# A change to a kernel

A Trainium2 kernel in Tile for eight cores. Each change is traced through the code before it is run; then its result is given, and at the end why.

## The inputs

From the reference program:

~~~python
kernel_name = 'mk_early_fusion_d1_tok_img768_r4_259458'
~~~

The reference program's inputs, by name, type and shape, before any split over the cores:

~~~text
x: bfloat16 [8, 3, 224, 224]
txt: bfloat16 [8, 128, 192]
L0_tok_w: bfloat16 [192, 768]
L0_tok_b: bfloat16 [192]
L0_tok_cls_token: bfloat16 [1, 1, 192]
L0_tok_pos_embedding: bfloat16 [1, 730, 192]
L0_attn_W1: bfloat16 [192, 384]
L0_attn_b1: bfloat16 [384]
L0_attn_W2: bfloat16 [192, 384]
L0_attn_b2: bfloat16 [384]
L0_attn_conv_w: bfloat16 [384, 1, 4]
L0_attn_conv_b: bfloat16 [384]
L0_attn_Wf: bfloat16 [384, 192]
L0_attn_bf: bfloat16 [192]
L0_attn_A: bfloat16 [384, 16]
L0_attn_WB: bfloat16 [384, 16]
L0_attn_bB: bfloat16 [16]
L0_attn_WC: bfloat16 [384, 16]
L0_attn_bC: bfloat16 [16]
L0_attn_WD: bfloat16 [384, 384]
L0_attn_bD: bfloat16 [384]
L0_attn_Dvec: bfloat16 [384]
L0_ffn_phi: bfloat16 [192, 64, 1]
L0_ffn_scale: bfloat16 [1]
L0_ffn_w1: bfloat16 [64, 192, 768]
L0_ffn_b1: bfloat16 [64, 768]
L0_ffn_w2: bfloat16 [64, 768, 192]
L0_ffn_b2: bfloat16 [64, 192]
~~~

## The kernel

This version passes the check below.

~~~python
import concourse.bass as bass
import concourse.tile as tile
from concourse import mybir
from concourse.libnrt import PhysicalAddress, get_dma_mask_from_physical, logical_to_physical_core_id
BF = mybir.dt.bfloat16
F32 = mybir.dt.float32
ACTF = mybir.ActivationFunctionType
OP = mybir.AluOpType
AX = mybir.AxisListType
ET = mybir.EngineType
RG = [list(range(8))]
ALL8 = ("core_a", "core_b", "hbm")
T = 858
D = 192
H = 384
NE = 64
EL = 8
FH = 768
TP = 896
TA = 512
ROWS = (128, 128, 128, 128, 128, 128, 90)
def input_shard_spec():
    return {
        "x": (ALL8, None, None, None),
        "txt": (ALL8, None, None),
        "L0_ffn_w1": (ALL8, None, None),
        "L0_ffn_b1": (ALL8, None),
        "L0_ffn_w2": (ALL8, None, None),
        "L0_ffn_b2": (ALL8, None),
    }
def to_pa(arm, rank):
    logical = arm.logical - arm.logical % 8 + rank
    return PhysicalAddress.from_phys(logical_to_physical_core_id(logical, arm.node_id_4), node_id=arm.node_id_4)
def kernel(tc, ins, outs):
    nc = tc.nc
    with (
        tc.sbuf_pool(name="c", bufs=1) as cp,
        tc.sbuf_pool(name="w", bufs=6) as wp,
        tc.psum_pool(name="ps", bufs=1) as pp,
        nc.allow_low_precision(reason="bf16 activations"),
        tc.manual_schedule(engines={ET.PE, ET.DVE, ET.Activation, ET.Pool, ET.SP}),
    ):
        body(tc, nc, ins, outs[0], cp, wp, pp)
def tok(ap, j):
    if j < 4:
        return ap[:, j:TA:4]
    if j < 6:
        return ap[:, TA + j - 4 : 768 : 2]
    return ap[:, 768:T]
def body(tc, nc, ins, out, cp, wp, pp):
    V, S, G, PE = nc.vector, nc.scalar, nc.gpsimd, nc.tensor
    PSB = {"t": 3, "s": 3, "x": 2}
    ones = cp.tile([128, 128], BF, name="ones")
    V.memset(ones[:], 1.0)
    def ps(tag, dt=F32, fill=0):
        t = pp.tile([128, 512], F32, name="ps_" + tag, tag=tag, bufs=PSB[tag])
        for _ in range(fill):
            PE.matmul(t[:, 0:128], lhsT=ones[:], rhs=ones[:], start=True, stop=True)
        return t[:].bitcast(BF) if dt == BF else t[:]
    def row(ap):
        return ap.rearrange("(o d) -> o d", o=1)
    x_sb = cp.tile([84, 8, 224], BF, name="x_sb")
    tw = cp.tile([96, 2, 768], BF, name="tw")
    P = cp.tile([128, 7, D], BF, name="P")
    clsr = cp.tile([1, 2, D], BF, name="clsr")
    tokb = cp.tile([128, D], BF, name="tokb")
    cwb = cp.tile([128, H, 4], BF, name="cwb")
    cols = cp.tile([128, 3, 3], BF, name="cols")
    cw4 = cp.tile([128, 3, 4], BF, name="cw4")
    W1a = cp.tile([128, H], BF, name="W1a")
    W1b = cp.tile([128, H], BF, name="W1b")
    W2a = cp.tile([128, H], BF, name="W2a")
    W2b = cp.tile([128, H], BF, name="W2b")
    WfX = cp.tile([128, 3, 256], BF, name="WfX")
    bfb = cp.tile([128, D], BF, name="bfb")
    bfc = cp.tile([128, 2], BF, name="bfc")
    phA = cp.tile([128, NE], BF, name="phA")
    phB = cp.tile([64, NE], BF, name="phB")
    scl = cp.tile([128, 1], BF, name="scl")
    w1e = cp.tile([97, EL, 2, FH], BF, name="w1e")
    w2e = cp.tile([128, EL, 6 * D], BF, name="w2e")
    b2r = cp.tile([1, EL, D], BF, name="b2r")
    pos = ins["L0_tok_pos_embedding"]
    txt = ins["txt"]
    col = lambda n: ins[n].rearrange("(k p) -> p k", p=128)
    phi = ins["L0_ffn_phi"].rearrange("d n o -> d (n o)")
    W1, W2, bf = ins["L0_attn_W1"], ins["L0_attn_W2"], ins["L0_attn_bf"]
    nc.sync.dma_start(out=x_sb[:], in_=ins["x"][0].rearrange("c (y i) w -> (c y) i w", i=8))
    nc.scalar.dma_start(out=tw[:], in_=ins["L0_tok_w"].rearrange("(k p) f -> p k f", p=96))
    tiny = cp.tile([1, 8], F32, name="tiny")
    V.memset(tiny[:], 1.0)
    S.sqrt(tiny[:, 6:7], tiny[:, 7:8])
    ident = cp.tile([128, 128], BF, name="ident")
    G.memset(ident[:], 0.0)
    G.affine_select(
        out=ident[:], in_=ident[:], compare_op=OP.not_equal, fill=1.0, base=0,
        pattern=[[-1, 128]], channel_multiplier=1,
    )
    V.memset(P[:, 4:7, :], 0.0)
    nc.sync.dma_start(out=P[:, 0:4, :], in_=pos[0, 0:512, :].rearrange("(p a) d -> p a d", a=4))
    nc.sync.dma_start(out=phA[:], in_=phi[0:128])
    nc.sync.dma_start(out=cwb[:], in_=ins["L0_attn_conv_w"].rearrange("(u c) o k -> u (c o) k", u=1).broadcast_to([128, H, 4]))
    nc.sync.dma_start(out=P[0:96, 4:6, :], in_=pos[0, 512:704, :].rearrange("(p a) d -> p a d", a=2))
    nc.sync.dma_start(out=P[96:109, 4:6, :], in_=pos[0, 704:730, :].rearrange("(p a) d -> p a d", a=2))
    nc.sync.dma_start(out=WfX[:, :, 0:D], in_=ins["L0_attn_Wf"].rearrange("(k p) f -> p k f", p=128))
    nc.sync.dma_start(out=W1a[:], in_=W1[0:128])
    nc.sync.dma_start(out=W1b[0:64], in_=W1[128:192])
    nc.sync.dma_start(out=W1b[64:128], in_=W1[128:192])
    nc.sync.dma_start(out=W2a[:], in_=W2[0:128])
    nc.sync.dma_start(out=W2b[0:64], in_=W2[128:192])
    nc.sync.dma_start(out=W2b[64:128], in_=W2[128:192])
    for i, n in enumerate(("L0_attn_conv_b", "L0_attn_b1", "L0_attn_b2")):
        nc.sync.dma_start(out=cols[:, i, :], in_=col(n))
    nc.sync.dma_start(out=cw4[:], in_=ins["L0_attn_conv_w"].rearrange("(m p) o k -> p m (o k)", p=128))
    nc.sync.dma_start(out=bfb[:], in_=row(bf).broadcast_to([128, D]))
    nc.gpsimd.dma_start(out=tokb[:], in_=row(ins["L0_tok_b"]).broadcast_to([128, D]))
    nc.gpsimd.dma_start(out=phB[:], in_=phi[128:192])
    nc.gpsimd.dma_start(out=clsr[:, 0, :], in_=ins["L0_tok_cls_token"][0])
    nc.gpsimd.dma_start(out=clsr[:, 1, :], in_=pos[0, 0:1, :])
    nc.gpsimd.dma_start(out=P[0:90, 6, :], in_=txt[0, 38:128, :])
    nc.gpsimd.dma_start(out=P[109:112, 4:6, :], in_=txt[0, 0:6, :].rearrange("(p a) d -> p a d", a=2))
    nc.gpsimd.dma_start(out=P[112:128, 4:6, :], in_=txt[0, 6:38, :].rearrange("(p a) d -> p a d", a=2))
    nc.gpsimd.dma_start(out=scl[:], in_=row(ins["L0_ffn_scale"]).broadcast_to([128, 1]))
    nc.sync.dma_start(out=bfc[:, 0:1], in_=bf[0:128].rearrange("(p o) -> p o", o=1))
    nc.sync.dma_start(out=bfc[0:64, 1:2], in_=bf[128:192].rearrange("(p o) -> p o", o=1))
    for q in range(2):
        es = slice(q * 4, q * 4 + 4)
        nc.sync.dma_start(
            out=w1e[0:96, es].rearrange("p e k f -> p (e k) f"),
            in_=ins["L0_ffn_w1"][es].rearrange("e (k p) f -> p (e k) f", p=96),
        )
        nc.sync.dma_start(
            out=w2e[:, es], in_=ins["L0_ffn_w2"][es].rearrange("e (p c) d -> p e (c d)", p=128)
        )
        if q == 0:
            nc.sync.dma_start(out=w1e[96:97, :, 1, :], in_=ins["L0_ffn_b1"].rearrange("(o e) f -> o e f", o=1))
            nc.sync.dma_start(out=b2r[:], in_=ins["L0_ffn_b2"].rearrange("(o e) d -> o e d", o=1))
    mhalf = cp.tile([128, 7], F32, name="mhalf")
    V.memset(mhalf[:], -0.5)
    xA = cp.tile([128, 3 + T], BF, name="xA")
    xB = cp.tile([128, 3 + T], BF, name="xB")
    V.memset(xA[:, 0:3], 0.0)
    V.memset(xB[:, 0:3], 0.0)
    agT = cp.tile([128, 3, TP], BF, name="agT")
    V.memset(agT[:, :, T:], 0.0)
    xr = cp.tile([97, 2, 32, EL], BF, name="xr")
    V.memset(xr[:], 0.0)
    V.memset(xr[96:97, 1, :, :], 1.0)
    h1b = cp.tile([128, 7, 256], BF, name="h1b")
    V.memset(h1b[:, 6, D:], 0.0)
    PT = cp.tile([128, 3, 1 + 28 * 27], BF, name="PT")
    V.memset(PT[:, :, 0:1], 0.0)
    xb = cp.tile([84, 28, 64], BF, name="xb")
    for lo, hi, eng in ((0, 10, V.tensor_copy), (18, 28, S.copy), (10, 18, V.tensor_copy)):
        eng(
            out=xb[:, lo:hi, :].bitcast(F32).rearrange("p b (i j) -> p b i j", i=8),
            in_=x_sb[:].bitcast(F32)[:, :, lo * 4 : hi * 4].rearrange("p i (b j) -> p b i j", j=4),
        )
    twb = cp.tile([96, 2, 6, 128], BF, name="twb")
    for k in range(2):
        (V.tensor_copy, S.copy)[k](
            out=twb[:, k].bitcast(F32).rearrange("p q (x i j) -> p q i x j", x=2, i=8),
            in_=tw[:, k].bitcast(F32).rearrange("p (q i x j) -> p q i x j", q=6, i=8, x=2),
        )
    sqA = cp.tile([128, NE], BF, name="sqA")
    sqB = cp.tile([64, NE], BF, name="sqB")
    G.tensor_tensor(out=sqA[:], in0=phA[:], in1=phA[:], op=OP.mult)
    G.tensor_tensor(out=sqB[:], in0=phB[:], in1=phB[:], op=OP.mult)
    crow = cp.tile([1, D], F32, name="crow")
    G.tensor_tensor(out=crow[:], in0=clsr[:, 0, :], in1=clsr[:, 1, :], op=OP.add)
    W1cA = cp.tile([128, 4, H], BF, name="W1cA")
    W1cB = cp.tile([128, 2, H], BF, name="W1cB")
    cwv = cwb[:].rearrange("p c k -> p k c")
    cwT = cp.tile([128, 4, 128], BF, name="cwT")
    PTv = PT[:, :, 1:].rearrange("p c (y b) -> p c y b", y=28)
    twT = cp.tile([128, 6, D], BF, name="twT")
    def tw_tr(h, eng):
        pt = ps("t", BF)
        for q in range(3):
            for k in range(2):
                PE.transpose(
                    pt[:, q * D + k * 96 : q * D + k * 96 + 96], twb[:, k, h * 3 + q, :], ident[0:96, 0:96]
                )
        eng(out=twT[:, h * 3 : h * 3 + 3, :], in_=pt[:, 0 : 3 * D].rearrange("p (q d) -> p q d", q=3))
    for g, (lo, hi, tag, eng) in enumerate(
        ((0, 9, "s", V.tensor_copy), (9, 18, "s", S.copy), (18, 23, "s", V.tensor_copy), (23, 27, "x", S.copy))
    ):
        pt = ps(tag, BF, fill=25 if g == 0 else 0)
        for bx in range(lo, hi):
            q = bx - lo
            PE.transpose(
                pt[:, q * 84 : q * 84 + 84], xb[:, bx : bx + 2, :].rearrange("p b f -> p (b f)"), ident[0:84, 0:84]
            )
        eng(
            out=PTv[:, :, :, lo:hi],
            in_=pt[:, 0 : (hi - lo) * 84].rearrange("p (b c y) -> p c y b", b=hi - lo, c=3),
        )
    tw_tr(0, V.tensor_copy)
    tw_tr(1, S.copy)
    h1 = cp.tile([128, 7, D], BF, name="h1")
    st = cp.tile([128, 7, 6], F32, name="st")
    mv = cp.tile([128, 7, 2], F32, name="mv")
    rs = cp.tile([128, 7], F32, name="rs")
    sd = cp.tile([128, 7], F32, name="sd")
    xn = cp.tile([128, 7, D], BF, name="xn")
    hp = {}
    def s1_mm(j, fill=0):
        pt = ps("s" if j == 3 else "t", fill=fill)[:, 0:D]
        m = (128, 128, 128, 128, 109, 109, 0)[j]
        base, step = (j, 4) if j < 4 else (TA + j - 4, 2)
        if m < 128:
            PE.matmul(pt, lhsT=ident[:], rhs=P[:, j, :], start=True, stop=(j == 6))
        for c in range(3 if m else 0):
            for dy in range(2):
                s0 = base + dy * 27
                PE.matmul(
                    pt[0:m], lhsT=PT[:, c, s0 : s0 + step * (m - 1) + 1 : step], rhs=twT[:, c * 2 + dy, :],
                    start=(m == 128 and c == 0 and dy == 0), stop=(m < 128 and c == 2 and dy == 1),
                )
        if m == 128:
            PE.matmul(pt, lhsT=ident[:], rhs=P[:, j, :], start=False, stop=True)
        hp[j] = pt
    def s1_st(*js):
        for j in js:
            if j < 4:
                V.bn_stats(st[:, j, :], hp[j])
                S.copy(out=h1[:, j, :], in_=hp[j])
            else:
                V.bn_stats(st[:, j, :], h1[:, j, :])
        for j in js:
            V.bn_aggr(mv[:, j, :], st[:, j, :])
    def s1_rs(lo, hi):
        V.tensor_scalar(out=rs[:, lo:hi], in0=mv[:, lo:hi, 1], scalar1=1e-5, scalar2=None, op0=OP.add)
        G.tensor_tensor(out=rs[:, lo:hi], in0=rs[:, lo:hi], in1=mhalf[:, lo:hi], op=OP.pow)
    def s1_rs_sqrt(lo, hi, meanwhile):
        V.tensor_scalar(out=rs[:, lo:hi], in0=mv[:, lo:hi, 1], scalar1=1e-5, scalar2=None, op0=OP.add)
        S.sqrt(rs[:, lo:hi], rs[:, lo:hi])
        if meanwhile:
            meanwhile()
        V.reciprocal(rs[:, lo:hi], rs[:, lo:hi])
    def s1_hb(b):
        n = 2 if b < 3 else 1
        sl = slice(2 * b, 2 * b + n)
        G.tensor_tensor(
            out=h1b[:, sl, 0:D], in0=h1[:, sl, :], in1=bfb[:].unsqueeze(1).broadcast_to([128, n, D]), op=OP.add
        )
    def s1_norm(j):
        V.tensor_scalar(
            out=xn[:, j, :], in0=h1[:, j, :], scalar1=mv[:, j, 0:1],
            scalar2=rs[:, j : j + 1], op0=OP.subtract, op1=OP.mult,
        )
    def s1_tr(lo, hi, fill=0):
        pa, pb = ps("x", BF, fill), ps("s", BF)
        for j in range(lo, hi):
            c = slice((j - lo) * 128, (j - lo + 1) * 128)
            PE.transpose(pa[:, c], xn[:, j, 0:128], ident[:])
        for j in range(lo, hi):
            c = slice((j - lo) * 128, (j - lo + 1) * 128)
            PE.transpose(pb[0:64, c], xn[:, j, 128:192], ident[:])
        pc = pb[0:64]
        if lo == 0:
            pc = ps("s")[64:128]
            for j in range(4):
                PE.matmul(
                    pc[:, j * 128 : (j + 1) * 128], lhsT=xn[:, j, 128:192], rhs=ident[:], start=(j == 0), stop=(j == 3),
                    tile_position=(0, 64),
                )
        for l, h in ((lo, hi),) if lo == 0 else ((4, 6), (6, 7)):
            t0, n = ((0, 512), None, (512, 256), (768, 90))[l // 2]
            a = h - l
            s0 = (l - lo) * 128
            f = lambda ap: ap[:, s0 : s0 + n].rearrange("p (a q) -> p a q", a=a)
            w = lambda ap, c: ap[:, c + t0 : c + t0 + n].rearrange("p (q a) -> p a q", a=a)
            V.tensor_copy(out=w(xA, 3), in_=f(pa))
            (V.tensor_copy if lo else S.copy)(out=w(xB[0:64], 3), in_=f(pb[0:64]))
            V.tensor_copy(out=w(xB[64:128], 2), in_=f(pc))
    cbt = cp.tile([128, 3], F32, name="cbt")
    b2c = cp.tile([128, 3], F32, name="b2c")
    nb1 = cp.tile([128, 3], F32, name="nb1")
    cw3 = cp.tile([128, 3, 3], F32, name="cw3")
    cv = cp.tile([128, 3, 3], BF, name="cv")
    def conv_w(eng, h0, h1):
        n, hs_ = h1 - h0, slice(h0, h1)
        cw = cwv[:, :, hs_] if eng is G else cwT[:]
        b = lambda w, k: w[:, hs_].unsqueeze(1).broadcast_to([w.shape[0], k, n])
        eng.tensor_tensor(out=W1cA[:, :, hs_], in0=cw, in1=b(W1a[:], 4), op=OP.mult)
        for lo in (0, 64):
            eng.tensor_tensor(
                out=W1cB[lo : lo + 64, :, hs_], in0=cw[lo : lo + 64, lo // 64 : 4 : 2], in1=b(W1b[lo : lo + 64], 2),
                op=OP.mult,
            )
    def conv_bias():
        G.tensor_scalar(out=nb1[:], in0=cols[:, 1, :], scalar1=-1.0, scalar2=None, op0=OP.mult)
        G.tensor_copy(out=cw3[:, 2, :], in_=cw4[:, :, 0])
        G.tensor_tensor(out=cw3[:, 1, :], in0=cw3[:, 2, :], in1=cw4[:, :, 1], op=OP.add)
        G.tensor_tensor(out=cw3[:, 0, :], in0=cw3[:, 1, :], in1=cw4[:, :, 2], op=OP.add)
        G.tensor_tensor(
            out=cv[:].rearrange("p m t -> p t m"), in0=cw3[:], in1=nb1[:].unsqueeze(1).broadcast_to([128, 3, 3]),
            op=OP.mult,
        )
    def conv_cbt():
        G.tensor_tensor(out=cbt[:], in0=cw3[:, 0, :], in1=cw4[:, :, 3], op=OP.add)
        G.tensor_tensor(out=cbt[:], in0=cbt[:], in1=cols[:, 1, :], op=OP.mult)
        G.tensor_tensor(out=cbt[:], in0=cbt[:], in1=cols[:, 0, :], op=OP.add)
    def conv_cols():
        G.tensor_copy(out=cwc[:], in_=cw4[:])
        G.tensor_copy(out=b2c[:], in_=cols[:, 2, :])
    cwc = cp.tile([128, 3, 4], F32, name="cwc")
    gs, act_in = {}, {}
    def s2_mm(items, c0, c1):
        items = [(w, m, tag, c0 - (back[0] if back else 0)) for w, m, tag, *back in items]
        pt = [ps(it[2]) for it in items]
        for p, (w, m, _, c) in zip(pt, items):
            PE.matmul(
                p[:, 0 : c1 - c], lhsT=w[0][:, m * 128 : m * 128 + 128], rhs=xA[:, 3 + c : 3 + c1], start=True, stop=False
            )
        for i, (p, (w, m, _, c)) in enumerate(zip(pt, items)):
            r, o = slice(64 * i, 64 * i + 64), 3 - i
            PE.matmul(
                p[:, 0 : c1 - c], lhsT=w[1][r, m * 128 : m * 128 + 128], rhs=xB[r, o + c : o + c1],
                start=False, stop=True,
            )
        return pt
    A_W, G_W = (W1a, W1b), (W2a, W2b)
    def s2_gsilu(m, p, c0, c1):
        gs[m] = wp.tile([128, 512], BF, name="g_sb")
        S.activation(gs[m][:, 0 : c1 - c0], p[:, 0 : c1 - c0], ACTF.Silu, bias=b2c[:, m : m + 1])
    def s2_g(ms, c0, c1, tag):
        for m, p in zip(ms, s2_mm([(G_W, m, tag) for m in ms], c0, c1)):
            s2_gsilu(m, p, c0, c1)
    as_ = {}
    def s2_silu(m, c0, c1, src):
        as_[m] = wp.tile([128, 512], BF, name="a_sb")
        S.activation(as_[m][:, 0 : c1 - c0], src, ACTF.Silu, bias=cbt[:, m : m + 1])
    def s2_mul(m, c0, c1, eng=V):
        n = c1 - c0
        eng.tensor_tensor(out=agT[:, m, c0:c1], in0=as_[m][:, 0:n], in1=gs[m][:, 0:n], op=OP.mult)
    def s2_a(m, c0, c1, later=False):
        n = c1 - c0
        ms = slice(m * 128, m * 128 + 128)
        pa = ps("s")
        for tap in range(4):
            PE.matmul(
                pa[:, 0:n], lhsT=W1cA[:, tap, ms], rhs=xA[:, c0 + tap : c1 + tap], start=(tap == 0), stop=False
            )
        if c0 == 0:
            PE.matmul(pa[:, 0:3], lhsT=ident[:], rhs=cv[:, m, :], start=False, stop=False)
        for i in range(2):
            PE.matmul(
                pa[:, 0:n], lhsT=W1cB[:, i, ms], rhs=xB[:, c0 + 2 * i : c1 + 2 * i], start=False, stop=(i == 1)
            )
        s2_silu(m, c0, c1, pa[:, 0:n])
        if not later:
            s2_mul(m, c0, c1)
    up, ca = {}, {}
    def s2_u_act(m, i):
        ca.setdefault(m, []).append(cp.tile([128, TA], BF, name=f"ca{m}{i}"))
        sh = 1 - i
        S.activation(ca[m][i][:, sh:], up[m][:, 0 : TA - sh], ACTF.Copy, scale=cwc[:, m, 2 + i : 3 + i])
    def s2_u_dve(m, i):
        t, tap = ca[m][i], 1 - i
        sh = 3 - tap
        if i == 0:
            V.tensor_copy(out=t[:, 0:1], in_=cv[:, m, 0:1])
        else:
            V.tensor_tensor(out=t[:, 1:3], in0=t[:, 1:3], in1=cv[:, m, 1:3], op=OP.add)
        V.scalar_tensor_tensor(
            out=t[:, sh:], in0=up[m][:, 0 : TA - sh], scalar=cwc[:, m, tap : tap + 1], in1=t[:, sh:],
            op0=OP.mult, op1=OP.add,
        )
        if i == 1:
            a, b = ca[m]
            V.tensor_tensor(out=a[:], in0=a[:], in1=b[:], op=OP.add)
    phcA = cp.tile([128, NE], BF, name="phcA")
    phcB = cp.tile([64, NE], BF, name="phcB")
    rn = cp.tile([128, NE], F32, name="rn")
    pm = cp.tile([128, NE], F32, name="pm")
    pn_ = []
    def phi_prep():
        pn = ps("x")
        pn_.append(pn)
        for i, (o, r) in enumerate(((0, sqA), (NE, phA), (0, sqB), (NE, phB))):
            PE.matmul(pn[:, o : o + NE], lhsT=ones[0 : r.shape[0], 0:128], rhs=r[:], start=(i == 0), stop=(i == 3))
        V.tensor_scalar(out=rn[:], in0=pn[:, 0:NE], scalar1=1e-24, scalar2=None, op0=OP.max)
        S.sqrt(rn[:], rn[:])
    def phi_pm():
        S.activation(pm[:], pn_[0][:, NE : 2 * NE], ACTF.Copy, scale=-1.0 / D)
    def phi_mean():
        for w, p, k in ((phcA, phA, 128), (phcB, phB, 64)):
            G.tensor_tensor(out=w[:], in0=pm[0:k], in1=p[:], op=OP.add)
    def phi_inv(h):
        V.reciprocal(rn[:, h * 32 : h * 32 + 32], rn[:, h * 32 : h * 32 + 32])
    def phi_scale():
        G.tensor_scalar(out=rn[:], in0=rn[:], scalar1=scl[:], scalar2=None, op0=OP.mult)
        for w, k in ((phcA, 128), (phcB, 64)):
            G.tensor_tensor(out=w[:], in0=w[:], in1=rn[0:k], op=OP.mult)
    WfTA = cp.tile([128, H], BF, name="WfTA")
    WfTB = cp.tile([64, H], BF, name="WfTB")
    bfp = cp.tile([128, NE], F32, name="bfp")
    wfp = []
    def wf_tr(k):
        if not wfp:
            pa = ps("x", BF)
            wfp.extend((pa, pa[:, 512:1024]))
        d0, d1 = ((0, 128), (128, 192))[k]
        for m in range(3):
            PE.transpose(wfp[k][0 : d1 - d0, m * 128 : m * 128 + 128], WfX[:, m, d0:d1], ident[:])
    def wf_phi():
        pw = ps("x")
        for k, (w, b, ph) in enumerate(((WfTA, bfc[:, 0:1], phcA), (WfTB, bfc[0:64, 1:2], phcB))):
            for m in range(4):
                l = w[:, m * 128 : m * 128 + 128] if m < 3 else b.broadcast_to([b.shape[0], 128])
                PE.matmul(
                    pw[:, m * NE : m * NE + NE], lhsT=l, rhs=ph[:], start=(k == 0 and m == 0), stop=(k == 1 and m == 3)
                )
        wfp.append(pw)
    def wf_phi_out():
        pw = wfp[2]
        o = pw[:, 3 * NE : 4 * NE]
        V.tensor_copy(out=WfX[:, :, D:], in_=pw[:, 0 : 3 * NE].rearrange("p (m e) -> p m e", m=3))
        V.tensor_copy(out=bfp[:], in_=o)
    def u1(lo, hi):
        pu = ps("x")
        for k, (x, ph) in enumerate(((xA, phcA), (xB[0:64], phcB))):
            js = range(4) if lo == 0 else (4, 6, 5)
            for j in js:
                o = pu[0 : ROWS[j], (j - lo) * NE : (j - lo + 1) * NE]
                PE.matmul(
                    o, lhsT=tok(x[:, 3:], j), rhs=ph[:], start=(k == 0 and j == lo), stop=(k == 1 and j == js[-1])
                )
        for j in range(lo, hi):
            k = ROWS[j]
            V.scalar_tensor_tensor(
                out=h1b[0:k, j, D:], in0=pu[0:k, (j - lo) * NE : (j - lo + 1) * NE], scalar=sd[0:k, j : j + 1],
                in1=bfp[0:k], op0=OP.mult, op1=OP.add,
            )
    h2 = cp.tile([128, 7, D], BF, name="h2")
    st2 = cp.tile([128, 7, 6], F32, name="st2")
    mv2 = cp.tile([128, 7, 2], F32, name="mv2")
    s2t = cp.tile([128, 7], F32, name="s2t")
    q2 = cp.tile([128, 7], F32, name="q2")
    xn2 = cp.tile([128, 7, D + 1], BF, name="xn2")
    G.memset(xn2[:, :, D:], 1.0)
    L = cp.tile([128, 7, NE], BF, name="L")
    h2p = {}
    def s3_mm(j, ms):
        if ms[0] == 0:
            h2p[j] = ps({2: "s", 3: "x"}.get(j, "t"))[:, 0:256]
        pt = h2p[j]
        for m in ms:
            l = tok(agT[:, m], j) if j < 6 else agT[:, m, 768:TP]
            PE.matmul(pt, lhsT=l, rhs=WfX[:, m, :], start=(m == 0), stop=(m == 2 and j >= 4))
        if j < 4:
            s3_h1(j, True)
    def s3_h1(j, stop):
        PE.matmul(h2p[j], lhsT=ident[:], rhs=h1b[:, j, :], start=False, stop=stop)
    def s3_stat(lo, hi):
        js = slice(lo, hi)
        for j in range(lo, hi):
            V.bn_stats(st2[:, j, :], h2p[j][:, 0:D])
            S.copy(out=h2[:, j, :], in_=h2p[j][:, 0:D])
        for j in range(lo, hi):
            V.bn_aggr(mv2[:, j, :], st2[:, j, :])
        V.tensor_scalar(
            out=q2[:, js], in0=mv2[:, js, 1], scalar1=float(D), scalar2=1e-24 * 1e-5, op0=OP.mult, op1=OP.max
        )
        G.tensor_tensor(out=s2t[:, js], in0=q2[:, js], in1=mhalf[:, js], op=OP.pow)
    def s3_L(j, act=False):
        if act:
            S.activation(L[:, j, :], h2p[j][:, D:], ACTF.Copy, scale=s2t[:, j : j + 1])
            return
        V.tensor_scalar(out=L[:, j, :], in0=h2p[j][:, D:], scalar1=s2t[:, j : j + 1], scalar2=None, op0=OP.mult)
    def s3_norm(j, eng=V):
        eng.tensor_scalar(
            out=xn2[:, j, 0:D], in0=h2[:, j, :], scalar1=mv2[:, j, 0:1], scalar2=s2t[:, j : j + 1],
            op0=OP.subtract, op1=OP.mult,
        )
    neg = cp.tile([NE, 512], BF, name="neg")
    nmx = cp.tile([NE, 2], F32, name="nmx")
    nmb = cp.tile([NE, 2], BF, name="nmb")
    ff = cp.tile([NE, 1], F32, name="ff")
    G.memset(L[:, 6, :], 0.0)
    dk = cp.tile([128, 7, NE], BF, name="dk")
    xsE = cp.tile([NE, D + 1], BF, name="xsE")
    GR = ((0, 4), (4, 7))
    LT = {}
    def lt(g, fill=0):
        lo, hi = GR[g]
        pt = LT[g] = ps("x", BF, fill)
        for j in range(lo, hi):
            k = ROWS[j]
            PE.transpose(pt[0:NE, (j - lo) * 128 : (j - lo) * 128 + k], L[0:k, j, :], ident[0:k, 0:k])
    def lt_n(g):
        return sum(ROWS[j] for j in range(*GR[g]))
    def lt_max(g):
        src = LT[g][0:NE, 0 : lt_n(g)]
        if g == 0:
            V.tensor_reduce(out=nmb[:, 0:1], in_=src, axis=AX.X, op=OP.max, negate=True)
        else:
            V.tensor_scalar(
                out=neg[:, 0 : lt_n(g)], in0=src, scalar1=-1.0, scalar2=nmx[:, 0:1], op0=OP.mult, op1=OP.min,
                accum_out=nmb[:, 1:2],
            )
    def lt_nmx(g):
        V.tensor_copy(out=nmx[:, g : g + 1], in_=nmb[:, g : g + 1])
    EL_ = {}
    def e_mm(g):
        lo, hi = GR[g]
        if g not in EL_:
            EL_[g] = ps("s")[:, 0 : (hi - lo) * NE]
            PE.matmul(EL_[g], lhsT=ident[:], rhs=L[:, lo:hi, :].rearrange("p j n -> p (j n)"), start=True, stop=False)
            return
        PE.matmul(
            EL_[g], lhsT=nmb[:, g : g + 1].broadcast_to([NE, 128]),
            rhs=ident[0:NE, 0:NE].unsqueeze(1).broadcast_to([NE, hi - lo, NE]), start=False, stop=True,
        )
    def e_exp(g):
        lo, hi = GR[g]
        S.activation(dk[:, lo:hi, :].rearrange("p j n -> p (j n)"), EL_[g], ACTF.Exp)
    def disp2a(fill=0):
        px = ps("s", fill=fill)
        for j in range(4):
            PE.matmul(px[0:NE, 0 : D + 1], lhsT=dk[:, j, :], rhs=xn2[:, j, :], start=(j == 0), stop=(j == 3))
        return px
    def disp2b(fill=0):
        px = ps("s", fill=fill)
        for i, (j, k) in enumerate(((4, 128), (5, 128), (6, 90), (None, NE))):
            for q in (0, 1):
                l, r = (xn2[0:k, j, :], dk[0:k, j, :]) if i < 3 else (xsE[:], ident[0:NE, 0:NE])
                PE.matmul(
                    px[0:97, q * NE : (q + 1) * NE], lhsT=l[:, q * 96 : q * 96 + 97], rhs=r,
                    start=(i == 0 and q == 0), stop=(i == 3 and q == 1),
                )
        return px
    cm = cp.tile([128, 7], F32, name="cm")
    ce = cp.tile([128, 7, NE], F32, name="ce")
    cs = cp.tile([128, 7], F32, name="cs")
    cn = cp.tile([128, 7, NE], BF, name="cn")
    cT = cp.tile([NE, TP], BF, name="cT")
    def b7(ap, g):
        lo, hi = GR[g]
        return ap[:, lo:hi].unsqueeze(2).broadcast_to([128, hi - lo, NE])
    def comb_max(lo, hi):
        V.reduce_max(cm[:, lo:hi], L[:, lo:hi, :], axis=AX.X)
    def comb_sub(g):
        js = slice(*GR[g])
        G.tensor_tensor(out=ce[:, js, :], in0=L[:, js, :], in1=b7(cm, g), op=OP.subtract)
    def comb_exp(g):
        js = slice(*GR[g])
        S.activation(ce[:, js, :], ce[:, js, :], ACTF.Exp)
    def comb2(g, eng):
        js = slice(*GR[g])
        V.reduce_sum(cs[:, js], ce[:, js, :], axis=AX.X)
        V.reciprocal(cs[:, js], cs[:, js])
        eng.tensor_tensor(out=cn[:, js, :], in0=ce[:, js, :], in1=b7(cs, g), op=OP.mult)
    def comb_tr(g, eng, bank):
        lo, hi = GR[g]
        pt = bank.bitcast(BF)
        for j in range(lo, hi):
            PE.transpose(pt[0:NE, (j - lo) * 128 : (j - lo + 1) * 128], cn[:, j, :], ident[:])
        eng(out=cT[:, lo * 128 : hi * 128], in_=pt[0:NE, 0 : (hi - lo) * 128])
    phi_prep()
    def p_add(a, b, k):
        V.tensor_tensor(
            out=P[0:k, a:b, :], in0=P[0:k, a:b, :], in1=tokb[0:k].unsqueeze(1).broadcast_to([k, b - a, D]), op=OP.add
        )
    p_add(0, 4, 128)
    p_add(4, 6, 109)
    phi_inv(0)
    phi_inv(1)
    phi_pm()
    phi_mean()
    S.copy(out=cwT[:], in_=cwv[:, :, 256:384])
    for j in range(4):
        s1_mm(j)
    S.copy(out=hp[0][0:1], in_=crow[:])
    s1_st(0, 1)
    s1_rs(0, 2)
    phi_scale()
    s1_st(2, 3)
    wf_tr(0)
    wf_tr(1)
    s1_mm(4)
    s1_mm(5)
    s1_mm(6)
    S.copy(out=WfTA[:], in_=wfp[0][:, 0:H])
    s1_rs_sqrt(2, 4, lambda: (s1_norm(0), s1_norm(1)))
    S.activation(tiny[:, 0:1], tiny[:, 1:2], ACTF.Silu)
    for j in range(4, 7):
        S.copy(out=h1[:, j, :], in_=hp[j])
    s1_norm(2)
    s1_norm(3)
    V.tensor_copy(out=WfTB[:], in_=wfp[1][0:64, 0:H])
    conv_cols()
    conv_w(G, 0, 128)
    s1_tr(0, 4)
    wf_phi()
    s1_st(4, 5, 6)
    conv_bias()
    s1_rs(4, 7)
    conv_cbt()
    wf_phi_out()
    conv_w(V, 256, 384)
    up[1], g1 = s2_mm([(A_W, 1, "t"), (G_W, 1, "t")], 0, TA)
    s2_u_act(1, 0)
    s2_u_act(1, 1)
    s2_gsilu(1, g1, 0, TA)
    s2_g((0, 2), 0, TA, "s")
    for j in range(4, 7):
        s1_norm(j)
    s2_a(0, 0, TA, later=True)
    s2_u_dve(1, 0)
    s1_tr(4, 7)
    s2_u_dve(1, 1)
    s1_hb(0)
    s1_hb(1)
    s1_hb(2)
    s1_hb(3)
    s2_mul(0, 0, TA, G)
    ya = cp.tile([NE, D], BF, name="ya")
    ys = cp.tile([8, EL, D], BF, name="ys")
    y = cp.tile([128, 8, D], BF, name="y")
    NB = (1, 2, 2, 2)
    P3 = ((0, 4, 128, 0, 4), (4, 6, 128, TA, 2), (6, 8, 45, 768, 2))
    P4 = ((0, 2, 128, 0, 4), (2, 4, 128, 2, 4)) + P3[1:]
    PIECES = (P3, P4, P3, P3)
    yr = [
        [cp.tile([pc[2], nb, pc[1] - pc[0], D], BF, name=f"yr{g}_{i}") for i, pc in enumerate(PIECES[g])]
        for g, nb in enumerate(NB)
    ]
    yall = [t for g in yr for t in g]
    fl = lambda ap: ap.rearrange("p a d -> p (a d)")
    with tc.collective(replica_groups=RG, shared_outs=[xr[:, :, 0:8, :], ya[:]] + [t[:] for t in yall], sems=15) as cc:
        V.reciprocal(sd[:], rs[:])
        s2_a(2, 0, TA)
        ub, g1 = s2_mm([(A_W, 1, "t", 3), (G_W, 1, "t")], TA, T)
        cb = [cp.tile([128, T - TA], BF, name=f"cb{i}") for i in range(2)]
        for i in range(2):
            S.activation(cb[i][:], ub[:, 2 + i : 2 + i + T - TA], ACTF.Copy, scale=cwc[:, 1, 2 + i : 3 + i])
        s2_silu(1, 0, TA, ca[1][0][:])
        for i in range(2):
            V.scalar_tensor_tensor(
                out=cb[i][:], in0=ub[:, 1 - i : 1 - i + T - TA], scalar=cwc[:, 1, 1 - i : 2 - i], in1=cb[i][:],
                op0=OP.mult, op1=OP.add,
            )
        G.tensor_tensor(out=cb[0][:], in0=cb[0][:], in1=cb[1][:], op=OP.add)
        s2_mul(1, 0, TA)
        s2_gsilu(1, g1, TA, T)
        s2_g((0, 2), TA, T, "s")
        s2_a(0, TA, T, later=True)
        u1(0, 4)
        s2_mul(0, TA, T)
        for j in range(4):
            s3_mm(j, (0, 1, 2))
        s2_silu(1, TA, T, cb[0][:])
        s2_mul(1, TA, T, G)
        s3_stat(0, 2)
        s3_stat(2, 4)
        nb2 = cp.tile([128, 4], F32, name="nb2")
        G.tensor_tensor(out=nb2[:], in0=mv2[:, 0:4, 0], in1=s2t[:, 0:4], op=OP.mult)
        G.tensor_scalar(out=nb2[:], in0=nb2[:], scalar1=-1.0, scalar2=None, op0=OP.mult)
        def s3_norm_act(j):
            S.activation(
                xn2[:, j, 0:D], h2[:, j, :], ACTF.Identity, scale=s2t[:, j : j + 1], bias=nb2[:, j : j + 1]
            )
        s3_L(0, act=True)
        s3_L(1, act=True)
        u1(4, 7)
        s2_a(2, TA, T)
        s3_L(2, act=True)
        s3_L(3, act=True)
        s3_norm(0, G)
        S.activation(tiny[:, 2:3], tiny[:, 3:4], ACTF.Exp)
        for j in range(4, 7):
            s3_mm(j, (0, 1))
        for j in range(4, 7):
            s3_h1(j, False)
        for j in range(4, 7):
            s3_mm(j, (2,))
        s3_norm(1)
        comb_max(0, 2)
        s3_stat(4, 5)
        s3_stat(5, 7)
        s3_norm_act(2)
        s3_norm_act(3)
        lt(0)
        e_mm(0)
        lt_max(0)
        s3_L(4)
        comb_max(2, 4)
        comb_sub(0)
        s3_L(5)
        s3_L(6, act=True)
        ps("s", fill=24)
        e_mm(0)
        e_exp(0)
        comb_exp(0)
        s3_norm(4, G)
        lt_nmx(0)
        s3_norm(5)
        ps("s", fill=3)
        lt(1)
        e_mm(1)
        lt_max(1)
        lt_nmx(1)
        px0 = disp2a()
        e_mm(1)
        ps("s", fill=6)
        S.activation(ff[:], nmx[:, 0:1], ACTF.Exp, bias=nmx[:, 1:2], scale=-1.0)
        e_exp(1)
        s3_norm(6)
        V.tensor_scalar(out=xsE[:], in0=px0[0:NE, 0 : D + 1], scalar1=ff[:], scalar2=None, op0=OP.mult)
        comb_max(4, 7)
        comb_sub(1)
        comb_exp(1)
        S.activation(tiny[:, 4:5], tiny[:, 5:6], ACTF.Gelu)
        xsT = cp.tile([97, 2, NE], BF, name="xsT")
        px = disp2b()
        V.tensor_copy(out=xsT[:], in_=px[0:97, 0 : 2 * NE].rearrange("p (k n) -> p k n", k=2))
        inc = cc.remote_dma_broadcast_einops(
            xr[:, :, 0:8, :], xsT[:], remote_sem=cc.sems[0], rearrange="R p k (S e) -> S p k R e"
        )
        cc.wait_inc(cc.sems[0], inc, acquire=[xr[:, :, 0:8, :]])
        def y_lhs(s):
            if s < 6:
                return ident[:], cT[:, s * 128 : (s + 1) * 128], h2[:, s, :]
            return ident[0:90, s - 6 : 90 : 2], cT[:, 768 + s - 6 : T : 2], h2[0:90, 6, :]
        yp = {}
        def y_pre(b):
            yp[b] = ps("t" if b < 3 else "x")
            for i in range(2):
                l, _, r = y_lhs(2 * b + i)
                PE.matmul(yp[b][0 : l.shape[1], i * D : i * D + D], lhsT=l, rhs=r, start=(i == 0), stop=False)
        hs = cp.tile([128, 2, 6, 128], BF, name="hs")
        hT = cp.tile([128, EL, 6, 8], BF, name="hT")
        rt = cp.tile([128, 2], F32, name="rt")
        def l1_sum():
            pt = ps("x")
            for q in range(2):
                for e4 in range(4):
                    PE.matmul(
                        pt[e4 * 32 : e4 * 32 + 32, q : q + 1], lhsT=xr[:, 1, :, q * 4 + e4], rhs=ident[0:97, 96:97],
                        start=(q == 0), stop=(q == 1), tile_position=(0, e4 * 32),
                    )
            V.reciprocal(rt[:], pt[:, 0:2])
        def l1(q, h):
            pt = ps("t")
            for k in range(2):
                for e4 in range(4):
                    e, pr = q * 4 + e4, 96 + k
                    PE.matmul(
                        pt[e4 * 32 : e4 * 32 + 32, 0:384],
                        lhsT=xr[0:pr, k, :, e],
                        rhs=w1e[0:pr, e, k, :].rearrange("k (p c) -> k c p", c=6)[:, 3 * h : 3 * h + 3, :],
                        start=(k == 0), stop=(k == 1), tile_position=(0, e4 * 32),
                    )
            S.activation(
                hs[:, q, 3 * h : 3 * h + 3, :].rearrange("p c f -> p (c f)"), pt[:, 0:384], ACTF.Gelu,
                scale=rt[:, q : q + 1],
            )
        def l1_tr(q, h):
            pt = ps("x" if (q, h) == (0, 0) else "t", BF)
            for i in range(3):
                PE.transpose(pt[:, i * 128 : i * 128 + 128], hs[:, q, 3 * h + i, :], ident[:])
            V.tensor_copy(
                out=hT[:, 4 * q : 4 * q + 4, 3 * h : 3 * h + 3, :].rearrange("p e c b -> p c e b"),
                in_=pt[:, 0:384].rearrange("p (c e b) -> p c e b", c=3, e=4)[:, :, :, 0:8],
            )
        py = {}
        def l2(q, cs_):
            for c in cs_:
                for e4 in range(4):
                    e = q * 4 + e4
                    PE.matmul(
                        py[q][e4 % 2][e4 * 32 : e4 * 32 + 8, 0:D],
                        lhsT=ones[0:1, 0:8] if c == 6 else hT[:, e, c, :],
                        rhs=b2r[:, e, :] if c == 6 else w2e[:, e, c * D : (c + 1) * D],
                        start=(c == 6), stop=(c == 5), tile_position=(0, e4 * 32),
                    )
        def ys_out(q):
            for e4 in range(4):
                e = q * 4 + e4
                (V.tensor_copy if e4 % 2 else S.copy)(out=ys[:, e, :], in_=py[q][e4 % 2][e4 * 32 : e4 * 32 + 8, 0:D])
        py[0] = (ps("s"), ps("s"))
        comb2(0, V)
        comb2(1, V)
        l2(0, (6,))
        ps("t", fill=16)
        py[1] = (ps("s"), ps("x"))
        l2(1, (6,))
        l1_sum()
        l1(0, 0)
        l1(0, 1)
        l1(1, 0)
        l1(1, 1)
        l1_tr(0, 0)
        l1_tr(0, 1)
        l1_tr(1, 0)
        l2(0, (0, 1, 2))
        l1_tr(1, 1)
        l2(0, (3, 4, 5))
        ys_out(0)
        l2(1, (0, 1, 2, 3, 4, 5))
        ys_out(1)
        comb_tr(0, S.copy, ps("s"))
        comb_tr(1, V.tensor_copy, ps("s"))
        inc = cc.remote_dma_broadcast_einops(
            ya[:], ys[:], remote_sem=cc.sems[1], rearrange="R S e d -> S (R e) d"
        )
        cc.wait_inc(cc.sems[1], inc, acquire=[ya[:]])
        for b in range(4):
            y_pre(b)
        for b in range(4):
            k = 128 if b < 3 else 45
            for i in range(2):
                _, l, _ = y_lhs(2 * b + i)
                PE.matmul(yp[b][0:k, i * D : i * D + D], lhsT=l, rhs=ya[:], start=False, stop=(i == 1))
            (S.copy if b % 2 else V.tensor_copy)(
                out=y[0:k, 2 * b : 2 * b + 2, :], in_=yp[b][0:k, 0 : 2 * D].rearrange("p (a d) -> p a d", a=2)
            )
        def store(b0, nb, piece, src, eng=nc.sync):
            lo, hi, k, t0, step = piece
            base, a = (0, t0) if step == 4 else (t0, 0)
            dst = out[b0 : b0 + nb, base : base + k * step, :].rearrange("b (p a) d -> p b a d", a=step)
            eng.dma_start(
                out=dst[:, :, a : a + hi - lo, :].rearrange("p b a d -> p b (a d)"),
                in_=src.rearrange("p b a d -> p b (a d)"),
            )
        def runs(ranks):
            got = []
            for slot, r in enumerate(ranks):
                if got and got[-1][0] + got[-1][2] == r:
                    got[-1][2] += 1
                else:
                    got.append([r, slot, 1])
            return got
        for arm in tc.SwitchCoreId([ET.Pool, ET.SP, ET.Activation]):
            rank = arm.logical % 8
            pas = [to_pa(arm, r) for r in range(8)]
            root = pas[0]
            eng = [p.pnc // 2 for p in pas]
            paths = [[r for r in range(1, 8) if eng[r] == e] for e in (eng[0], 3 - eng[0], eng[0] ^ 1, 3 - (eng[0] ^ 1))]
            mask = [get_dma_mask_from_physical(pas[r].phys, root.phys) if r else 0 for r in range(8)]
            kinds = [(ranks, PIECES[g], yr[g], cc.sems[(2, 5, 9, 12)[g] :]) for g, ranks in enumerate(paths)]
            if rank:
                for ranks, pieces, bufs, sems in kinds:
                    if rank in ranks:
                        for (lo, hi, k, _, _), buf, sem in zip(pieces, bufs, sems):
                            cc.remote_dma(
                                fl(buf[:, ranks.index(rank)]), fl(y[0:k, lo:hi, :]), remote_sem=sem,
                                pid=root.pnc, routing_id=root.rid, dma_engine_mask=mask[rank],
                            )
            else:
                cc.wait_entry_barrier(synchronizes=[yr[0][0][:]])
                for ranks, pieces, bufs, sems in kinds:
                    for buf, sem in zip(bufs, sems):
                        cc.wait_inc(sem, sum(bin(mask[r]).count("1") for r in ranks), acquire=[buf[:]])
                for i, piece in enumerate(P3):
                    lo, hi, k, _, _ = piece
                    store(0, 1, piece, y[0:k, lo:hi, :].unsqueeze(1), nc.scalar if i else nc.sync)
                order = [(0, 0), (1, 0), (0, 1), (1, 1), (0, 2), (1, 2), (1, 3)]
                for g, i in order + [(g, i) for i in range(3) for g in (2, 3)]:
                    for r, slot, n in runs(paths[g]):
                        store(r, n, PIECES[g][i], yr[g][i][:, slot : slot + n], nc.scalar if g == 0 and i else nc.sync)
~~~

## The check

Each version is built for the chip and then run in the instruction-level simulator with its race detector on. The run must end, and the outputs must be finite and agree with the reference within bounds. A version can fail by a data race, a semaphore race, a deadlock, NaN or inf, wrong values, a read of memory that it has not written, or a refusal by the build. The simulator fills memory that was never written with NaN and refuses most reads of bytes that still belong to an earlier tile. Tile gives a tile its slot at its first write; tiles of one tag take their slots in the order in which the code first writes them, while other ready work may be reordered; a deadlock over slots is found when the kernel is built.

## Change 1, to the kernel above

~~~diff
--- before.py
+++ after.py
@@ -552,7 +552,11 @@
         js = slice(*GR[g])
         V.reduce_sum(cs[:, js], ce[:, js, :], axis=AX.X)
         V.reciprocal(cs[:, js], cs[:, js])
-        eng.tensor_tensor(out=cn[:, js, :], in0=ce[:, js, :], in1=b7(cs, g), op=OP.mult)
+        by4 = lambda ap, p: ap[:, js, :].rearrange(p, e=4)
+        eng.tensor_tensor(
+            out=by4(cn, "p j (e r) -> p j r e"), in0=by4(ce, "p j (r e) -> p j r e"),
+            in1=cs[:, js].unsqueeze(2).unsqueeze(3).broadcast_to([128, GR[g][1] - GR[g][0], 16, 4]), op=OP.mult,
+        )
     def comb_tr(g, eng, bank):
         lo, hi = GR[g]
         pt = bank.bitcast(BF)
@@ -618,7 +622,7 @@
     s1_hb(3)
     s2_mul(0, 0, TA, G)
     ya = cp.tile([NE, D], BF, name="ya")
-    ys = cp.tile([8, EL, D], BF, name="ys")
+    ys = [cp.tile([128, 2, D], BF, name=f"ys{i}") for i in range(2)]
     y = cp.tile([128, 8, D], BF, name="y")
     NB = (1, 2, 2, 2)
     P3 = ((0, 4, 128, 0, 4), (4, 6, 128, TA, 2), (6, 8, 45, 768, 2))
@@ -778,17 +782,16 @@
                         start=(c == 6), stop=(c == 5), tile_position=(0, e4 * 32),
                     )
         def ys_out(q):
-            for e4 in range(4):
-                e = q * 4 + e4
-                (V.tensor_copy if e4 % 2 else S.copy)(out=ys[:, e, :], in_=py[q][e4 % 2][e4 * 32 : e4 * 32 + 8, 0:D])
+            V.tensor_copy(out=ys[0][0:72, q, :], in_=py[q][0][0:72, 0:D])
+            S.copy(out=ys[1][0:104, q, :], in_=py[q][1][0:104, 0:D])
         py[0] = (ps("s"), ps("s"))
         comb2(0, V)
-        comb2(1, V)
         l2(0, (6,))
-        ps("t", fill=16)
+        ps("t", fill=9)
         py[1] = (ps("s"), ps("x"))
         l2(1, (6,))
         l1_sum()
+        comb2(1, V)
         l1(0, 0)
         l1(0, 1)
         l1(1, 0)
@@ -804,8 +807,12 @@
         ys_out(1)
         comb_tr(0, S.copy, ps("s"))
         comb_tr(1, V.tensor_copy, ps("s"))
-        inc = cc.remote_dma_broadcast_einops(
-            ya[:], ys[:], remote_sem=cc.sems[1], rearrange="R S e d -> S (R e) d"
+        inc = sum(
+            cc.remote_dma_broadcast_einops(
+                ya[e4 * 16 : e4 * 16 + 16], ys[e4 % 2][e4 * 32 : e4 * 32 + 8], remote_sem=cc.sems[1],
+                rearrange="R S q d -> S (R q) d",
+            )
+            for e4 in range(4)
         )
         cc.wait_inc(cc.sems[1], inc, acquire=[ya[:]])
         for b in range(4):
~~~

### Trace

1. The diff, hunk by hunk.
 - `comb2`: the final multiply now writes `cn` with its 64 experts permuted, through two 4-D views and a doubly broadcast `cs`.
 - `ys`: one `[8, EL, D]` tile becomes two `[128, 2, D]` tiles, `ys0` and `ys1`.
 - `ys_out(q)`: four 8-partition copies become two wide ones, `py[q][0][0:72, 0:D]` on the Vector engine and `py[q][1][0:104, 0:D]` on the Scalar engine. PSUM tags "s" and "x" are read.
 - `comb2(1, V)` moves below `l1_sum()`, and the fill of a "t" tile drops from 16 to 9.
 - The `ya` broadcast becomes four, all on `cc.sems[1]`, with their increments summed.

2. Does the expert permutation agree on both sides? In `ce`, expert n is split `(r e)` with e=4, so r runs over 16 and n = 4r + e. In `cn` the column is `(e r)`, that is 16e + r. On the receive side, broadcast e4 fills `ya` rows e4\*16 to e4\*16+15, ordered `(R q)`, so row = 16\*e4 + 2R + q. The expert of rank R with local index q\*4 + e4 is 8R + 4q + e4 = 4(2R + q) + e4, so r = 2R + q. First trip: R=0, q=0, e4=0 gives row 0, expert 0. Middle: R=3, q=1, e4=2 gives expert 30, r=7, and row 39 = 16\*2 + 7. Last: R=7, q=1, e4=3 gives expert 63, row 63. `comb_tr` transposes `cn` columns into `cT` partitions, so `lhsT=l` and `rhs=ya[:]` contract on the same order.

3. Are the new `comb2` operands legal? For g=0, `js` covers 4 groups: `by4(cn)` is [128, 4, 16, 4], `by4(ce)` is the same, and `in1` is `cs[:, 0:4]` broadcast to [128, 4, 16, 4]. For g=1 the 4 becomes 3. All lie in SBUF and start at partition 0, so the two SBUF inputs share a quadrant. `cs[:, js]` is written by the reciprocal just above. The shapes agree.

4. Does moving `comb2(1, V)` lose a producer? Its inputs `ce[:, 4:7]` come from `comb_exp(1)`, earlier. Its output is read only in `comb_tr(1, ...)`, which is still later. Tile tracks the dependency. The shorter fill still writes `t[:, 0:128]` of a tile that nobody reads, so neither move takes away a wait.

5. Does the fourfold broadcast disturb the semaphore? `inc = sum(...)` over e4 = 0..3 adds the four returned counts and one `cc.wait_inc(cc.sems[1], inc, acquire=[ya[:]])` waits for the total. The four destinations, rows 0:16, 16:32, 32:48 and 48:64, cover `ya` without overlap. The source slices `ys[e4 % 2][e4 * 32 : e4 * 32 + 8]` are `ys0` rows 0:8 and 64:72, `ys1` rows 32:40 and 96:104; all lie inside 0:72 and 0:104. The internals of the broadcast are not printed, but the total-count wait cannot be met by a subset of the four.

6. Who writes every byte that `ys_out` now reads? The only writers of `py` are the matmuls in `l2`:
 `py[q][e4 % 2][e4 * 32 : e4 * 32 + 8, 0:D]`.
 For index 0, e4 = 0 writes partitions 0:8 and e4 = 2 writes 64:72. For index 1, e4 = 1 writes 32:40 and e4 = 3 writes 96:104. The `c == 6` trip uses `lhsT=ones[0:1, 0:8]`, which has 8 columns; the other trips use `hT[:, e, c, :]`, whose last dim is 8. No trip writes more than 8 partitions per e4.

7. Does something else initialise the remaining partitions? The tiles come from `py[0] = (ps("s"), ps("s"))` and `py[1] = (ps("s"), ps("x"))`, with `fill` at its default 0, so `for _ in range(fill)` issues nothing. No memset of them exists. The partitions 8:64 of index 0, and 0:32 and 40:96 of index 1, are thus never written under these tiles.

8. Could marking by quadrant help? The Trainium skill's PSUM page says that a matmul sets `has_written` for whole 32-partition quadrants, but leaves the data on inactive partitions untouched. In any case index 0 never touches the quadrant 32:64, nor index 1 the quadrants 0:32 and 64:96. So neither data nor bits are refreshed there.

9. What lies in those bytes? Tag "s" has three slots, and earlier "s" tiles wrote them on many partitions: `e_mm` fills 128 partitions, and `ps("s", fill=6)` writes `t[:, 0:128]` on all 128. `disp2b` wrote 0:97. So when `py[0][0]` takes its slot, partitions 8:64 still hold an earlier tile's bytes. The old copies read only `e4 * 32 : e4 * 32 + 8`, the rows written. Elsewhere the kernel pads instead: `xr` carries 32 columns per expert so that `l1` writes all 128 partitions before `ACTF.Gelu` reads them.

10. Would the junk matter for values? The rows that it reaches in `ys0` and `ys1` are never sent, by step 5. On values alone the output would be right, but the check refuses the read itself.

11. Other hazards of the wide copies: `py[q][0]` and `py[q][1]` are separate tiles, hence separate banks, so the Vector and Scalar reads do not collide. SBUF space falls, from 3072 bytes per partition for `ys` to 2 × 768.

12. Weighing. The permutation, the moved `comb2`, and the summed semaphore close. The read in `ys_out(0)`, `in_=py[q][0][0:72, 0:D]`, covers partitions 8:64, which no instruction writes in that tile. It occurs on every schedule and every core, ahead of the broadcast of `ya`. The forecast is a refusal of that read as stale or unwritten bytes.

Verdict before the run: it reads memory that it has not written, or goes out of bounds (chance of passing: 6 in 100).

### Result

The version read memory that it had not written, or went out of bounds.

~~~text
concourse.bass_interp.WorkerFailure: Worker process crashed during simulation: 1 (exit code 1), 2 (exit code 1), 3 (exit code 1), 4 (exit code 1), 5 (exit code 1), 6 (exit code 1), 7 (exit code 1), 8 (exit code 1)
Worker 1 raised RuntimeError: Attempt to read data for psum tensor ps_s_811 (id: 53) accessed memory that's potentially conflicting with
- ps_s_627 (line 56, id: 36)
- ps_s_761 (line 56, id: 46)
- ps_s_773 (line 56, 
~~~

## Trying a fix

Steps 7 and 12 found it: worker 1's refused `ps_s_811` is likely a `py` tile, read beyond its 8-row blocks; `ps_s_627`, `ps_s_761` and `ps_s_773` are earlier "s" tiles, before the message is cut. Each `py` tile needs one full-height write before its biases; this keeps both wide copies.

~~~diff
--- before.py
+++ after.py
@@ -773,4 +773,8 @@
         py = {}
         def l2(q, cs_):
+            for i in range(2 if cs_ == (6,) else 0):
+                PE.matmul(
+                    py[q][i][:, 0:D], lhsT=ones[0:1, 0:128], rhs=b2r[:, q * 4 + i, :], start=True, stop=True
+                )
             for c in cs_:
                 for e4 in range(4):
~~~

Four matmuls, one per `py` tile, now write 128 partitions by 192 columns with finite bias values. The later `c == 6` matmuls keep `start=True`, so they overwrite their own rows and the sums stay right; the padding rows are never sent. No tile or byte is added. The remaining risks are the simulator's view of rows whose written-bits a later start clears, and the four broadcasts, which the first fault may have hidden. Chance of passing: 85 in 100.

The patched version passed the check.

The run confirms that one full-height write per `py` tile makes the wide reads legal; which `py` tile was refused stays open, and the patched version was not run on a chip. The patch cures the fault: every row that `ys_out` reads is now written in its own tile. It gives up no part of the change and costs four added matmuls. What they add reaches only rows that are never sent, so they serve the check's rule and change no output. Both `py` pairs are mended, and the printed code shows no other such place.

## Why change 1 failed

The deciding rule is the check's, confirmed by the message: most reads of bytes that still belong to an earlier tile are refused, whatever is done with them later. Before the change, the narrow copies in `ys_out` kept to the rows that `l2` writes.

Only the check objects to this read: the broadcasts send just the eight-row slices, and the Trainium skill's PSUM page says unwritten PSUM merely keeps old data. This was not run on a chip.

The trace in hindsight. The forecast was right, by the real cause. Steps 6, 7 and 9 decided it, and they hold.

Step 12 picks `py[q][0][0:72, 0:D]` as the offending read. The message gives only an "s" tile. The patched version adds writes to the `py` tiles alone, so the tile is one of them, but `py[0][1]` carries the tag "s" too and fits as well.

The doubts of steps 2 to 5 (expert permutation, 4-D operands, moved `comb2`, summed increments) are settled for the simulator, because the patched version keeps all of those lines. Step 5 left the broadcast's internals open, as they are not printed.

To carry over. When several narrow PSUM copies are merged into one wide copy, list which partitions the matmuls write in that tile and compare them with the whole range read, even where the extra rows are discarded later.
